# A change to a kernel

A Trainium2 kernel in raw Bass. Each change is traced through the code before it is run; then its result is given, and at the end why.

## The inputs

From the reference program:

~~~python
kernel_name = 'mk_lm_tower_d1_tok_ids256_r4_29c906'
~~~

The reference program's inputs, by name, type and shape:

~~~text
x: int32 [8, 512]
L0_tok_token_emb: float32 [8000, 64]
L0_tok_instr_emb: float32 [1024, 64]
L0_tok_arg_emb: float32 [1024, 64]
L0_tok_gamma: float32 [64]
L0_tok_beta: float32 [64]
L0_attn_Wcq: float32 [64, 96]
L0_attn_q_norm_w: float32 [96]
L0_attn_Wq_nope: float32 [96, 512]
L0_attn_Wq_rope: float32 [96, 1024]
L0_attn_Wckv: float32 [64, 32]
L0_attn_kv_norm_w: float32 [32]
L0_attn_Wk_nope: float32 [32, 512]
L0_attn_Wv: float32 [32, 512]
L0_attn_Wk_rope: float32 [64, 64]
L0_attn_W_imp: float32 [64, 1]
L0_attn_Wsel_k: float32 [64, 1536]
L0_attn_Wsel_v: float32 [64, 512]
L0_attn_Wwin_k: float32 [64, 1536]
L0_attn_Wwin_v: float32 [64, 512]
L0_attn_Wgate: float32 [64, 3]
L0_attn_Wproj: float32 [512, 64]
L0_ffn_router_w: float32 [8, 64]
L0_ffn_w1: float32 [8, 64, 64]
L0_ffn_b1: float32 [8, 64]
L0_ffn_w2: float32 [8, 64, 64]
L0_ffn_b2: float32 [8, 64]
~~~

## The kernel

This version passes the check below. Parts that the changes do not touch are left out, as marked.

~~~python
import concourse.bass as bass
from concourse import mybir
from contextlib import ExitStack
B, T, C = 8, 512, 64
P = 128
NT = T // P
TILES = B * NT
NH, NOPE, ROPE, VD = 16, 32, 64, 32
HD = NOPE + ROPE
CQ, CKV = 96, 32
KEEP = 128
QW = NOPE + ROPE + NOPE
LAT = CQ + CKV + ROPE
LATP = LAT + NOPE
NE = 8
# ... lines 16 to 24 stand in the diff
        "L0_attn_Wsel_k", "L0_attn_Wsel_v", "L0_attn_Wwin_k", "L0_attn_Wwin_v", "L0_attn_Wgate",
        "L0_attn_Wproj", "L0_ffn_router_w", "L0_ffn_w1", "L0_ffn_b1", "L0_ffn_w2", "L0_ffn_b2"]
def tower(nc, d, out):
    fp32, bf16, fp16, i32 = mybir.dt.float32, mybir.dt.bfloat16, mybir.dt.float16, mybir.dt.int32
    ALU, ACT, AX = mybir.AluOpType, mybir.ActivationFunctionType, mybir.AxisListType
    ds = bass.ds
    ctx = ExitStack()
    with ctx:
        def sb(name, shape, dt=fp32):
            return ctx.enter_context(nc.sbuf_tensor(name, shape, dt))
# ... lines 35 to 38 left out
        cst = sb("cst", [P, K_END])
        ident = cst[:, K_ID:K_ID + P]
# ... lines 41 to 47 stand in the diff
        gamma_b = sb("gamma_b", [P, C])
# ... lines 49 to 65 left out
        rwT = sb("rwT", [P, NE])
# ... lines 67 to 77 stand in the diff
        lat_all = sb("lat_all", [P, TILES, LATP])
# ... lines 79 to 85 stand in the diff
        st = sb("st", [P, 6, 2 * TILES])
        vall = sb("vall", [P, 9, NH * VD])
        oT = sb("oT", [P, 4, T])
# ... lines 89 to 97 left out
        lat_b = sb("lat_b", [P, NT, LATP])
        xn_b = sb("xn_b", [P, NT, C])
        xnT_b = sb("xnT_b", [P, T])
# ... lines 101 to 120 left out
        ksT = [sb(f"ksT{i}", [P, KEEP]) for i in range(2)]
# ... lines 122 to 129 left out
        osum = sb("osum", [P, NT, VD])
# ... lines 131 to 138 stand in the diff
        O = ps("O", [P, 512])
        X = ps("X", [P, 512])
        s = {n: sem(n) for n in [
# ... lines 142 to 149 left out
            "scores_ready", "max_ready", "probs_ready", "pT_psum", "pT_hi", "pT_sb", "pv_done", "comb_done",
# ... lines 151 to 157 stand in the diff
            def __init__(self, eng, name):
                self.eng, self.sem, self.n = eng, s[name], 0
            def link(self, ins):
                ins.then_inc(self.sem, 1)
                self.n += 1
                self.eng.wait_ge(self.sem, self.n)
        VBANK = [S[0][:, 0:512], S[0][:, 512:1024], S[1][:, 0:512], S[1][:, 512:1024]]
        ZT = PT[:, 7 * P:8 * P]
        TBANK = [X[0:C, :], S[0][0:C, 0:512]]
        LEAD = ["cq", "k1", "qp0", "qp1", "sel", "kp0", "kp1", "qT0", "kT0", "sT0", "qT1"]
# ... lines 168 to 172 left out
        def xbase(b):
            return b * NX + len(LEAD)
# ... lines 175 to 177 left out
        def _(sp):
            def ld(dst, src, name):
                sp.dma_start(dst, src).then_inc(s[name], 16)
# ... lines 181 to 204 left out
            ld(rwT[0:C], d["c_rwT"], w)
            for c in range(4):
# ... lines 207 to 217 stand in the diff
                sp.dma_start(lat_b[:], lat_all[:, ds(b * NT, NT), :]).then_inc(s["ld_lat"], 16)
                sp.dma_start(xn_b[:], xn_all[:, ds(b * NT * C, NT * C)].rearrange("p (t c) -> p t c", t=NT)).then_inc(s["ld_lat"], 16)
            def load_ranks(b):
                sp.dma_start(rank_b[:], rankT[:, ds(b, 1), :].rearrange("p a t -> p (a t)")).then_inc(s["ld_rank"], 16)
# ... lines 222 to 225 left out
            sp.wait_ge(s["phaseA"], 1)
            load_ranks(0)
            with sp.Fori(0, B - 1) as b:
                sp.wait_ge(s["x_ready"], xbase(b) + x_lead("sel") + 1)
                load_latents(b + 1)
# ... lines 231 to 236 stand in the diff
                sp.dma_start(out_v[ds(b, 1)].rearrange("a p t c -> (a p) t c"),
                             h_all[:, ds(b * NT * C, NT * C)].rearrange("p (t c) -> p t c", t=NT)).then_inc(s["stored"], 16)
            sp.wait_ge(s["stored"], 16 * B)
        @block.gpsimd
        def _(g):
            ch = Chain(g, "pool_chain")
            g.memset(ones[:], 1.0).then_inc(s["kconst"], 1)
            g.memset(wknBD[:], 0.0).then_inc(s["kconst"], 1)
            g.memset(wimp[:], 0.0).then_inc(s["kconst"], 1)
            for i in range(2):
                g.memset(kk[i][:, :, 0:NOPE], 0.0).then_inc(s["kconst"], 1)
            g.memset(lat_all[:, :, LAT:LATP], 0.0).then_inc(s["kconst"], 1)
            for i in range(2):
# ... lines 250 to 255 stand in the diff
                for t in range(NT):
# ... lines 257 to 263 left out
            hf, hb = ROPE // 2, B // 2
# ... lines 265 to 300 left out
                g.tensor_tensor(o_b[:, :, ds(hh * VD, VD)], osum[:], obr[par][:, :, 2, :], ALU.add).then_inc(s["osum_done"], 1)
# ... lines 302 to 313 left out
            rope_k(0, 0, 0, xbase(0) + x_lead("kp0"))
# ... lines 315 to 326 stand in the diff
                split_values(1, b, NH - 1)
# ... lines 328 to 330 left out
                rope_q(1, b + 1, 1, xbase(b + 1) + x_lead("qp1"))
# ... lines 332 to 341 stand in the diff
                return nc.scalar.activation(dst, src, ACT.Copy)
            act.sem_inc(s["x_evac"], 1)
            act.sem_inc(s["probs_ready"], 2)
# ... lines 345 to 382 left out
            def probs(u, t, b, U):
                n1, n2, n3 = kblocks(t)
                par = u % 2
                act.wait_ge(s["max_ready"], U + 1)
                act.wait_ge(s["pT_psum"], U + 1)
                for k, (lo, n) in enumerate(((0, n1), (4 * P, n2), (5 * P, n3))):
# ... lines 389 to 395 stand in the diff
                act.wait_ge(s["pv_done"], U + 1)
                for lo, n in ((0, n1), (4 * P, P + n3)):
# ... lines 398 to 405 stand in the diff
                        evac(kwT[1 - p][:], X[:, 0:T], xb + x_index(0, "kT"))
# ... lines 407 to 410 left out
                    if t == 3 and last < 1:
                        evac(qT[p][:], X[:, 0:T], xb + x_index(0, "qT"))
# ... lines 413 to 425 stand in the diff
            def lead(kinds, i, nxt):
# ... lines 427 to 441 left out
                def attended(c):
                    act.wait_ge(s["oT_psum"], (b - 1) * 4 + c + 1)
                    copy(oT[:, c, :], PT[:, 0:512]).then_inc(s["oT_act"], 1)
# ... lines 445 to 459 left out
            for i in range(7):
                lead(LEAD, i, 0)
# ... lines 462 to 471 stand in the diff
            with act.Fori(0, B - 1) as b:
                heads(b)
# ... lines 474 to 516 stand in the diff
            ch = Chain(dve, "dve_chain")
            L = ch.link
            dve.sem_inc(s["comb_done"], 1)
            dve.sem_inc(s["pT_sb"], 1)
            dve.sem_inc(s["ffn_hs"], 4)
# ... lines 522 to 588 left out
            def bc(ap, shape):
                return ap.to_broadcast(shape)
# ... lines 591 to 598 left out
            def layernorm(dst, src, k, n0=0, n1=TILES):
                n = n1 - n0
                s3, d3, q3 = (x[:, n0 * C:n1 * C].rearrange("p (n c) -> p n c", c=C) for x in (src, dst, scr))
                m = st[:, 4, 0:n]
                L(v.tensor_reduce(m, s3, op=ALU.add, axis=AX.X))
                L(v.tensor_scalar(m, m, 1.0 / C, None, ALU.mult))
                L(v.tensor_tensor(d3, s3, bc(m.unsqueeze(2), [P, n, C]), ALU.subtract))
                L(v.tensor_tensor(q3, d3, d3, ALU.mult))
                L(v.tensor_reduce(st[:, 0, 0:n], q3, op=ALU.add, axis=AX.X))
                ins = v.tensor_scalar(st[:, 0, 0:n], st[:, 0, 0:n], 1.0 / C, 1e-5, ALU.mult, ALU.add)
                ins.then_inc(s["var_ready"], 1)
                rsqrt(n, k)
                return v.tensor_tensor(d3, d3, bc(st[:, 2, 0:n].unsqueeze(2), [P, n, C]), ALU.mult)
# ... lines 612 to 625 left out
                v.tensor_scalar(st[:, 0, TILES:], st[:, 5, TILES:], 1.0 / CKV, 1e-6, ALU.mult, ALU.add).then_inc(s["var_ready"], 1)
# ... lines 627 to 705 left out
                                ALU.mult).then_inc(s["comb_done"], 1)
# ... lines 707 to 713 stand in the diff
                    if nxt is not None and last == 1 and t == 1:
# ... lines 715 to 719 left out
                    if last < 2 or t < 1:
# ... lines 721 to 726 stand in the diff
                        value(b + 1, (t - 2) * 2 + 1)
# ... lines 728 to 732 left out
            def attended(b, c):
                dve.wait_ge(s["oT_psum"], b * 4 + c + 1)
                v.tensor_copy(oT[:, c, :], PT[:, 512:1024]).then_inc(s["oT_dve"], 1)
# ... lines 736 to 738 left out
                v.tensor_tensor(hb, O[:, 0:NT * C], hb, ALU.add).then_inc(s["h_done"], 1)
# ... lines 740 to 756 left out
            split_selected(0, xbase(0) + x_lead("sel"))
# ... lines 758 to 766 stand in the diff
                mark_selected(b + 1)
                nxt = xbase(b + 1) - len(LEAD)
# ... lines 769 to 827 stand in the diff
                    dve.wait_ge(s["ffn_gelu"], b * 4 + c + 1)
# ... lines 829 to 843 stand in the diff
            pe.sem_inc(s["pv_done"], 2)
            pe.sem_inc(s["pT_psum"], 2)
# ... lines 846 to 866 left out
            def transposes(name, sb_name, b_lo=0, b_hi=B, behind_evac=None):
                for b in range(b_lo, b_hi):
                    if b >= 2:
                        pe.wait_ge(s[sb_name], b - 1)
                    for t in range(NT):
                        n_ = (b * NT + t) * C
                        last = tp(TBANK[b % 2][:, t * P:(t + 1) * P], xn_all[:, n_:n_ + C], ident)
                    last.then_inc(s[name], 1)
                    if behind_evac is not None and b >= 1:
                        pe.wait_ge(s[sb_name], b)
                        behind_evac(b - 1)
# ... lines 878 to 963 left out
            def scores(u, t, par, U):
                pe.wait_ge(s["probs_ready"], U + 1)
                z = S[u % 2]
                n1, n2, n3 = kblocks(t)
                q = qT[par][:, t * P:(t + 1) * P]
# ... lines 969 to 979 stand in the diff
                    last = tp(PT[:, lo:lo + P], src[:, lo:lo + P], ident)
                last.then_inc(s["pT_psum"], 1)
            def values(u, t, p, U, first):
                pe.wait_ge(s["pT_sb"], U + 2)
# ... lines 984 to 987 left out
                for k, (blocks, v0) in enumerate((([0, 1, 2, 3][:t + 1], 0), ([4], 8),
# ... lines 989 to 991 left out
                    for j, (i, c, a) in enumerate(parts):
                        last = mm(o, w[:, c, blocks[i] * P:(blocks[i] + 1) * P],
# ... lines 994 to 1000 stand in the diff
# ... lines 1001 to 1011 left out
                    if last < 2 or t < 1:
                        if t == 1:
                            pe.wait_ge(s["x_evac"], xb + x_index(0, "kT") + 2)
# ... lines 1015 to 1021 stand in the diff
                    values(u, t, p, U + t, H)
# ... lines 1023 to 1035 left out
                def attended(c):
                    if c >= 2:
                        pe.wait_ge(s[["oT_act", "oT_dve"][c % 2]], (b - 1) * 2 + 1)
                    for t in range(NT):
                        last = tp(PT[:, (c % 2) * 512 + t * P:(c % 2) * 512 + (t + 1) * P], o_b[:, t, c * P:(c + 1) * P], ident)
                    last.then_inc(s["oT_psum"], 1)
# ... lines 1042 to 1068 left out
            def project(b, H):
                pe.wait_ge(s["comb_done"], H + 1)
                pe.wait_ge(s["oT_act"], b * 2 + 2)
                pe.wait_ge(s["oT_dve"], b * 2 + 2)
                for t in range(NT):
# ... lines 1074 to 1083 stand in the diff
            pe.wait_ge(s["rank_ready"], 1)
# ... lines 1085 to 1094 left out
            with pe.Fori(0, B - 1) as b:
                heads(b)
                nxt = xbase(b + 1) - len(LEAD)
                for p in range(2):
# ... lines 1099 to 1148 stand in the diff
                    if c == 3:
                        last.then_inc(s["ffn_y"], 1)
                    if more:
                        weights(b + 1, c)
            def back(b, first=False):
                pe.wait_ge(s["ffn_yT"], b + 1)
                if not first:
                    pe.wait_ge(s["ffn_out1"], b)
                pe.nop(nofuse=True)
# ... lines 1158 to 1187 stand in the diff
    c[:, K_ID:K_ID + P] = np.eye(P)
# ... lines 1189 to 1193 left out
    for col, tab in ((K_COS, np.cos(ang)), (K_SIN, np.sin(ang))):
        for t in range(5):
# ... lines 1196 to 1202 stand in the diff
        pair[e, e // 2, e % 2] = 1.0
# ... lines 1204 to 1222 left out
~~~

## The check

Each version is built for the chip and then run in the instruction-level simulator with its race detector on. The run must end, and the outputs must be finite and agree with the reference within bounds. A version can fail by a data race, a semaphore race, a deadlock, NaN or inf, wrong values, a read of memory that it has not written, or a refusal by the build. The simulator fills memory that was never written with NaN and refuses most reads of bytes that still belong to an earlier tile. The race detector takes semaphore waits and drains, with what follows from them, as order. Queue order serves between TensorE's matmuls and transposes, except in the row-tile case below; on another engine it does not order a compute instruction's write after an earlier compute instruction's read, whatever the distance. It also counts as data races, when nothing orders them, two engines on one PSUM bank and 32-partition quadrant, reads included; two matmuls from different row tiles of one tiling mode into one bank and quadrant; and two Pool instructions in which different Q7 cores both read or both write the same 16 partitions, the cores being counted from each operand's start partition. A wait on an engine's compute instruction covers its earlier compute instructions. Most reads of SBUF or PSUM bytes last written under another tensor's name are refused, padding included.

## Change 1, to the kernel above

~~~diff
--- before.py
+++ after.py
@@ -16,9 +16,8 @@
 NEXT_ID = 5
 NEG = -3.0e38
 PARTS = [(0, 4), (4, 6), (6, B)]
-PARTS_FFN = [(0, 5), (5, B)]
 PSCALE = 2.0 ** 15
-K_ID, K_MASK, K_COS, K_SIN, K_IOTA, K_TRI, K_END = 0, 128, 384, 704, 1024, 1152, 1216
+K_ID, K_MASK, K_COS, K_SIN, K_IOTA, K_DESC, K_END = 0, 128, 384, 704, 1024, 1152, 1164
 ARGS = ["x", "L0_tok_token_emb", "L0_tok_instr_emb", "L0_tok_arg_emb", "L0_tok_gamma", "L0_tok_beta",
         "L0_attn_Wcq", "L0_attn_q_norm_w", "L0_attn_Wq_nope", "L0_attn_Wq_rope", "L0_attn_Wckv",
         "L0_attn_kv_norm_w", "L0_attn_Wk_nope", "L0_attn_Wv", "L0_attn_Wk_rope", "L0_attn_W_imp",
@@ -41,7 +40,8 @@
         cos5 = cst[:, K_COS:K_COS + 5 * ROPE].rearrange("p (t r) -> p t r", t=5)
         sin5 = cst[:, K_SIN:K_SIN + 5 * ROPE].rearrange("p (t r) -> p t r", t=5)
         iota_row = cst[:, K_IOTA:K_IOTA + P]
-        tri = cst[:, K_TRI:K_TRI + NE * NE].rearrange("p (a b) -> p a b", a=NE)
+        desc = cst[:, K_DESC:K_DESC + NE]
+        mhalf = cst[:, K_DESC + NE:K_DESC + NE + NT]
         mask_w = cst[:, K_MASK:K_MASK + 2 * P]
         mask_c = sb("mask_c", [P, T])
         ones = sb("ones", [P, P])
@@ -67,11 +67,14 @@
         w1 = sb("w1", [P, 2, 2, C])
         w2 = sb("w2", [P, NE // 2, C])
         b1 = sb("b1", [P, NE // 2])
-        b2 = sb("b2", [3 * NE, C])
-        b2_rest = sb("b2_rest", [3 * NE, C])
-        b2_parts = sb("b2_parts", [3 * NE, 3, P], bf16)
-        pairsel_in = sb("pairsel_in", [3 * NE, NE // 2, P])
-        pairsel = sb("pairsel", [3 * NE, NE // 2, P], bf16)
+        b2 = sb("b2", [P, C])
+        b2_rest = sb("b2_rest", [P, C])
+        b2_parts = sb("b2_parts", [P, 3, P], bf16)
+        pairsel_in = sb("pairsel_in", [P, NE // 2, P])
+        pairsel = sb("pairsel", [P, NE // 2, P], bf16)
+        bst = sb("bst", [P, NT, 6])
+        lnmv = sb("lnmv", [P, NT, 2])
+        lnr = sb("lnr", [P, NT])
         h_all = sb("h_all", [P, TILES * C])
         xn_all = sb("xn_all", [P, TILES * C])
         xnT_all = sb("xnT_all", [P, B * T])
@@ -79,7 +82,11 @@
         gl_all = sb("gl_all", [P, TILES, 3])
         gate_all = sb("gate_all", [P, B, 3])
         rankT = sb("rankT", [P, B, NT])
-        cT_all = lat_all[0:3 * NE].rearrange("p n c -> p (n c)")[:, 0:B * T // 2].bitcast(bf16)
+        lat_f = lat_all[:].rearrange("p n c -> p (n c)")
+        cT_all = lat_f[:, 0:3 * T // 2].bitcast(bf16)
+        cparts = lat_f[:, 1024:1024 + 3 * T].rearrange("p (g t k) -> p g t k", g=3, t=NT)
+        cpart_b = lat_f[:, 2560:2560 + TILES * NE // 2].bitcast(bf16).rearrange("p (n e) -> p n e", e=NE)
+        route = [lat_f[:, 3072 + i * TILES * NE:3072 + (i + 1) * TILES * NE].rearrange("p (n e) -> p n e", e=NE) for i in range(6)]
         big = sb("big", [P, 3, TILES * C])
         cur = big[:, 0, :]
         scr = big[:, 1:3, :].rearrange("p a n -> p (a n)")
@@ -131,8 +138,7 @@
         hT = [vall[:, i, :] for i in range(4)]
         hs = [vall[:, 4 + i, :] for i in range(4)]
         yT = vall[0:C, 8, :]
-        cparts = lat_b[:].rearrange("p t c -> p (t c)")[:, 0:TILES * 3 * NE].rearrange("p (n a e) -> p n a e", n=TILES, a=3)
-        cpart_b = lat_all[:].rearrange("p n c -> p (n c)")[:, B * T // 2:B * T // 2 + TILES * NE // 2].bitcast(bf16).rearrange("p (n e) -> p n e", e=NE)
+        logits = lat_f[:, 2816:2816 + TILES * NE]
         y1 = [o_b[:, i, 0:NT * C] for i in range(2)]
         S = [ps(f"S{i}", [P, 1024]) for i in range(2)]
         PT = ps("PT", [P, 1024])
@@ -151,7 +157,8 @@
             "coef_chain", "osum_part", "osum_done",
             "x_ready", "x_evac", "rope_tmp", "rope_q", "rope_k",
             "oT_psum", "oT_act", "oT_dve", "attn_psum", "h_done",
-            "t2_psum", "t2_sb", "rl_psum", "rexp_in", "rexp_out", "comb_ready", "pairsel_ready", "cT_psum", "cT_sb",
+            "ld_ffn", "ln_chain", "ln_stats", "ln_pool", "xn_row", "t2_psum", "t2_sb", "t2_up", "xn_kept", "rl_psum", "rl_sb",
+            "rexp_in", "rexp_out", "comb", "part_chain", "comb_ready", "pairsel_ready", "cT_psum", "cT_sb",
             "ffn_h", "ffn_gelu", "ffn_cb", "ffn_hs", "ffn_y", "ffn_yT", "ffn_back", "ffn_out1", "ffn_out", "stored"]}
         block = ctx.enter_context(nc.Block())
         class Chain:
@@ -207,11 +214,14 @@
                 ld(w1[(c % 2) * C:(c % 2) * C + C, c // 2], d["L0_ffn_w1"][2 * c:2 * c + 2].rearrange("e i o -> i e o"), w)
             ld(w2[:], d["L0_ffn_w2"].rearrange("(c e) i o -> (e i) c o", e=2), w)
             ld(b1[:], d["c_b1T"], w)
-            for i in range(3):
-                ld(b2[i * NE:(i + 1) * NE, :], d["L0_ffn_b2"], w)
-                ld(pairsel_in[i * NE:(i + 1) * NE], d["c_pair"].rearrange("e (c m) -> e c m", c=NE // 2), w)
             sp.wait_ge(s["kconst"], 3)
             ld(wimp[0:C, B - 1:B], d["L0_attn_W_imp"], "ld_wimp")
+            sp.wait_ge(s["kconst"], 8)
+            for g_ in range(4):
+                for i in range(3):
+                    r = 32 * g_ + i * NE
+                    ld(b2[r:r + NE, :], d["L0_ffn_b2"], "ld_ffn")
+                    ld(pairsel_in[r:r + NE], d["c_pair"].rearrange("e (c m) -> e c m", c=NE // 2), "ld_ffn")
             sp.wait_ge(s["lat_done"], 2)
             sp.wait_ge(s["xnT_sb"], B)
             def load_latents(b):
@@ -231,6 +241,12 @@
                 load_ranks(b + 1)
                 sp.wait_ge(s["x_ready"], xbase(b) + x_index(NH - 3, "kp") + 1)
                 load_rows(b + 1)
+            for b in range(B - 1):
+                sp.wait_ge(s["xn_row"], b + 2)
+                sp.dma_start(xn_all[:, b * NT * C:(b + 1) * NT * C].rearrange("p (t c) -> p t c", t=NT), xn_b[:]).then_inc(s["xn_kept"], 16)
+                sp.wait_ge(s["rl_psum"], b + 1)
+                for half in range(2):
+                    sp.dma_start(xnT_all[half * C:half * C + C, b * T:(b + 1) * T], xnT_b[0:C]).then_inc(s["t2_up"], 16)
             out_v = out.rearrange("b (t p) c -> b p t c", p=P)
             with sp.Fori(0, B) as b:
                 sp.wait_ge(s["ffn_out"], b + 1)
@@ -250,6 +266,11 @@
                 g.memset(vh[i][:, 0, :, VD:VD + 1], 1.0).then_inc(s["ones_col"], 1)
                 g.memset(vh[i][:, 1, :, VD:VD + 1], 0.0).then_inc(s["ones_col"], 1)
             g.sem_inc(s["osum_done"], 2)
+            g.memset(b2[:], 0.0).then_inc(s["kconst"], 1)
+            g.memset(pairsel_in[:], 0.0).then_inc(s["kconst"], 1)
+            g.sem_inc(s["xn_row"], 1)
+            g.sem_inc(s["xn_kept"], 16)
+            g.sem_inc(s["t2_up"], 32)
             g.wait_ge(s["idx_ready"], 1)
             tables = [d["L0_tok_token_emb"], d["L0_tok_instr_emb"], d["L0_tok_arg_emb"]]
             for b in range(B):
@@ -315,12 +336,48 @@
             rope_q(1, 0, 1, xbase(0) + x_lead("qp1"))
             rope_k(1, 0, 1, xbase(0) + x_lead("kp1"))
             split_first(0)
-            def heads(b):
+            def normalise(i, x3):
+                g.wait_ge(s["ln_stats"], i + 1)
+                g.wait_ge(s["xn_kept"], i * 16 + 16)
+                g.nop(nofuse=True)
+                h3 = h_all[:, ds(i * (NT * C), NT * C)].rearrange("p (t c) -> p t c", t=NT)
+                g.tensor_scalar(lnr[:], lnmv[:, :, 1], 1e-5, None, ALU.add).then_inc(s["ln_pool"], 1)
+                g.tensor_tensor(x3, h3, lnmv[:, :, 0:1].to_broadcast([P, NT, C]), ALU.subtract).then_inc(s["ln_pool"], 1)
+                g.wait_ge(s["ln_pool"], i * 3 + 2)
+                g.tensor_tensor(lnr[:], lnr[:], mhalf, ALU.pow).then_inc(s["ln_pool"], 1)
+                g.wait_ge(s["ln_pool"], i * 3 + 3)
+                g.tensor_tensor(x3, x3, lnr[:].unsqueeze(2).to_broadcast([P, NT, C]), ALU.mult).then_inc(s["xn_row"], 1)
+            def weight_parts(b_lo, b_hi, k):
+                n = slice(b_lo * NT, b_hi * NT)
+                c, w = route[0][:, n], route[5][:, n]
+                cb = cpart_b[:, n]
+                def place(i):
+                    for gr in range(3):
+                        lo, hi = max(b_lo, (0, 4, 7)[gr]), min(b_hi, (4, 7, 8)[gr])
+                        if lo < hi:
+                            for t in range(NT):
+                                j = 32 * (lo - (0, 4, 7)[gr]) + i * NE
+                                o = cparts[:, gr, t, 32 * (lo - (0, 4, 7)[gr]):32 * (hi - (0, 4, 7)[gr])]
+                                last = g.tensor_copy(o.rearrange("p (b k) -> p b k", k=32)[:, :, i * NE:(i + 1) * NE],
+                                                     w.rearrange("p (b t) e -> p b t e", t=NT)[:, lo - b_lo:hi - b_lo, t, :])
+                    return last
+                g.wait_ge(s["comb"], k)
+                for i in range(3):
+                    ch.link(g.tensor_copy(cb, c))
+                    ch.link(g.tensor_copy(w, cb))
+                    last = place(i)
+                    if i < 2:
+                        last = g.tensor_tensor(c, c, w, ALU.subtract)
+                        ch.link(last)
+                last.then_inc(s["comb_ready"], 1)
+            def heads(b, rows=False):
                 with g.Fori(0, NH // 2 - 1) as hp:
                     for par in range(2):
                         split_values(1 - par, b, hp * 2 + (par + 1))
                         rope_q(par, b, hp * 2 + (par + 2), xbase(b) + hp * 8 + x_index(par, "qp"))
                         rope_k(par, b, hp * 2 + (par + 2), xbase(b) + hp * 8 + x_index(par, "kp"))
+                        if rows and par == 0:
+                            normalise(hp, xn_b[:])
                         branch_sum(par, b, hp * 2 + par)
             with g.Fori(0, B - 1) as b:
                 heads(b)
@@ -332,10 +389,22 @@
                 branch_sum(1, b, NH - 1)
                 rope_k(1, b + 1, 1, xbase(b + 1) + x_lead("kp1"))
                 split_first(b + 1)
-            heads(B - 1)
+            g.wait_ge(s["ld_ffn"], 16 * 24)
+            ch.link(g.memset(b2_parts[:], 0.0))
+            ch.link(g.tensor_copy(b2_parts[:, 0, 0:C], b2[:]))
+            ch.link(g.tensor_tensor(b2_rest[:], b2[:], b2_parts[:, 0, 0:C], ALU.subtract))
+            ch.link(g.tensor_copy(b2_parts[:, 1, 0:C], b2_rest[:]))
+            g.tensor_tensor(b2_parts[:, 2, 0:C], b2_rest[:], b2_parts[:, 1, 0:C], ALU.subtract)
+            g.memset(lat_f[:, 1024:1024 + 3 * T], 0.0)
+            ch.link(g.tensor_copy(pairsel[:], pairsel_in[:]))
+            g.sem_inc(s["pairsel_ready"], 1)
+            heads(B - 1, True)
             split_values(1, B - 1, NH - 1)
             branch_sum(0, B - 1, NH - 2)
+            weight_parts(0, B - 1, 1)
             branch_sum(1, B - 1, NH - 1)
+            normalise(B - 1, xn_all[:, (B - 1) * NT * C:].rearrange("p (t c) -> p t c", t=NT))
+            weight_parts(B - 1, B, 2)
         @block.scalar
         def _(act):
             def copy(dst, src):
@@ -389,7 +458,7 @@
                     last = nc.scalar.activation(pr[par][:, lo:lo + n], S[par][:, lo:lo + n], ACT.Exp,
                                                 bias=negm[par][:, k:k + 1], scale=-1.0)
                 last.then_inc(s["probs_ready"], 1)
-            def take_hi(u, t, U, keys=None):
+            def take_hi(u, t, U, keys=None, rows=None):
                 par = u % 2
                 n1, n2, n3 = kblocks(t)
                 act.wait_ge(s["pT_psum"], U + 3)
@@ -398,8 +467,16 @@
                     last = nc.scalar.activation(pT[par][:, 0, lo:lo + n], PT[:, lo:lo + n], ACT.Copy, scale=PSCALE)
                     if lo > 0 and keys is not None:
                         last = copy(keys, ZT)
+                    if rows is not None and t == 1 and lo == 0:
+                        act.wait_ge(s["t2_up"], rows * 32 + 32)
+                        last = copy(xnT_b[0:C, 0:2 * P], PT[0:C, 2 * P:4 * P])
+                    if rows is not None and t == 2:
+                        i = 2 if lo == 0 else 3
+                        last = copy(xnT_b[0:C, i * P:(i + 1) * P], PT[0:C, 3 * P:4 * P] if lo == 0 else ZT[0:C])
+                    if rows is not None and t == 0 and lo == 0:
+                        last = copy(logits[:, ds(rows * (NT * NE), NT * NE)], PT[:, P:P + NT * NE])
                     last.then_inc(s["pT_hi"], 1)
-            def turn(b, U, xb, p, last, nxt=None):
+            def turn(b, U, xb, p, last, nxt=None, rows=None):
                 for t in range(NT):
                     u = p * NT + t
                     if t == 0 and last < 2:
@@ -413,13 +490,19 @@
                     if nxt is not None and last in (1, 2):
                         lead(LEAD[:7], (t - 1 if last == 1 else t + 3), nxt)
                     if last < 2 or t < 3:
-                        take_hi(u + 1, (t + 1) % NT, U + t + 1, ksT[1 - p][:] if t == 0 and last < 2 else None)
+                        take_hi(u + 1, (t + 1) % NT, U + t + 1, ksT[1 - p][:] if t == 0 and last < 2 else None, rows)
                     if nxt is not None and last == 2 and t >= 2:
                         if t == 2:
                             act.wait_ge(s["v_split"], b * NH + NH)
                         value(b + 1, (t - 2) * 2)
                     if last < 2 or t < 1:
                         probs(u + 3, (t + 3) % NT, b, U + t + 3)
+                    if last == 1 and nxt is None and t == 1:
+                        route_exp(0, B - 1, 1)
+            def route_exp(b_lo, b_hi, k):
+                act.wait_ge(s["rexp_in"], k)
+                e = route[0][:, b_lo * NT:b_hi * NT]
+                nc.scalar.activation(e, e, ACT.Exp).then_inc(s["rexp_out"], 1)
             def value(b, i):
                 act.wait_ge(s["v_psum"], b * 9 + i + 1)
                 copy(vall[:, i, :], VBANK[i % 4]).then_inc(s["v_act"], 1)
@@ -462,10 +545,11 @@
             value(0, 0)
             value(0, 2)
             behind(0, 0, 0, True)
-            def heads(b):
+            def heads(b, rows=False):
                 with act.Fori(0, NH // 2 - 1) as hp:
                     for p in range(2):
-                        turn(b, b * (NH * NT) + hp * 8 + p * NT, xbase(b) + hp * 8 + p * 4, p, 0)
+                        turn(b, b * (NH * NT) + hp * 8 + p * NT, xbase(b) + hp * 8 + p * 4, p, 0,
+                             rows=hp if rows and p == 1 else None)
             def last_heads(b, nxt):
                 for p in range(2):
                     turn(b, b * (NH * NT) + (NH - 2 + p) * NT, xbase(b) + (NH - 2 + p) * 4, p, 1 + p, nxt)
@@ -474,43 +558,42 @@
                 nxt = xbase(b + 1) - len(LEAD)
                 last_heads(b, nxt)
                 behind(b + 1, nxt, (b + 1) * (NH * NT), False)
-            heads(B - 1)
+            heads(B - 1, True)
             last_heads(B - 1, None)
-            for c in range(0, 4, 2):
-                act.wait_ge(s["oT_psum"], (B - 1) * 4 + c + 1)
-                copy(oT[:, c, :], PT[:, 0:512]).then_inc(s["oT_act"], 1)
-            for b in range(B):
-                for i, (b_lo, b_hi) in enumerate(PARTS_FFN):
-                    if b == (0, 2)[i]:
-                        act.wait_ge(s["var_ready"], 2 * len(PARTS) + 2 + i)
-                        n = (b_hi - b_lo) * NT
-                        nc.scalar.activation(st[:, 1, 0:n], st[:, 0, 0:n], ACT.Sqrt).then_inc(s["std_ready"], 1)
-                act.wait_ge(s["t2_psum"], b + 1)
-                copy(xnT_all[0:C, b * T:(b + 1) * T], TBANK[b % 2])
-                copy(xnT_all[C:P, b * T:(b + 1) * T], TBANK[b % 2]).then_inc(s["t2_sb"], 1)
-            act.wait_ge(s["rexp_in"], 1)
-            nc.scalar.activation(scr[:, 0:TILES * NE], scr[:, 0:TILES * NE], ACT.Exp).then_inc(s["rexp_out"], 1)
-            for b in range(B):
-                act.wait_ge(s["cT_psum"], b + 1)
-                copy(cT_all[:, b * T:(b + 1) * T], PT[0:3 * NE, (b % 2) * 512:(b % 2) * 512 + 512]).then_inc(s["cT_sb"], 1)
             def gelus(b):
                 for c in range(4):
                     act.wait_ge(s["ffn_h"], b * 4 + c + 1)
                     act.wait_ge(s["ffn_hs"], b * 4 + c + 1)
                     nc.scalar.activation(hT[c], S[c // 2][:, (c % 2) * 512:(c % 2) * 512 + 512], ACT.Gelu,
                                          bias=b1[:, c:c + 1]).then_inc(s["ffn_gelu"], 1)
-            def take_y(b, first):
+            def take_y(b):
                 act.wait_ge(s["ffn_y"], b + 1)
-                if not first:
+                if b > 0:
                     act.wait_ge(s["ffn_back"], b)
                 copy(yT, O[0:C, :]).then_inc(s["ffn_yT"], 1)
+            def take_weights(k, rows):
+                act.wait_ge(s["cT_psum"], k + 1)
+                copy(cT_all[0:rows, k * T:(k + 1) * T], X[0:rows, :]).then_inc(s["cT_sb"], 1)
+            def last_rows():
+                act.wait_ge(s["t2_psum"], 1)
+                copy(xnT_all[0:C, (B - 1) * T:], X[0:C, :])
+                copy(xnT_all[C:P, (B - 1) * T:], X[0:C, :]).then_inc(s["t2_sb"], 1)
             gelus(0)
-            gelus(1)
-            take_y(0, True)
-            with act.Fori(0, B - 2) as b:
-                gelus(b + 2)
-                take_y(b + 1, False)
-            take_y(B - 1, False)
+            for c in range(0, 4, 2):
+                act.wait_ge(s["oT_psum"], (B - 1) * 4 + c + 1)
+                copy(oT[:, c, :], PT[:, 0:512]).then_inc(s["oT_act"], 1)
+            take_weights(0, P)
+            take_weights(1, P)
+            for b in range(B):
+                if b < B - 1:
+                    gelus(b + 1)
+                take_y(b)
+                if b == 0:
+                    last_rows()
+                if b == 2:
+                    route_exp(B - 1, B, 2)
+                if b == 5:
+                    take_weights(2, 32)
         @block.vector
         def _(dve):
             v = nc.vector
@@ -707,7 +790,53 @@
             def value(b, i):
                 dve.wait_ge(s["v_psum"], b * 9 + i + 1)
                 v.tensor_copy(vall[:, i, :], VBANK[i % 4]).then_inc(s["v_dve"], 1)
-            def turn(b, H, p, last, nxt=None):
+            def row_stats(i):
+                dve.wait_ge(s["xn_row"], i + 1)
+                for t in range(NT):
+                    last = v.bn_stats(bst[:, t, :], h_all[:, ds(i * (NT * C) + t * C, C)])
+                last.then_inc(s["ln_chain"], 1)
+                dve.wait_ge(s["ln_chain"], i + 1)
+                dve.nop(nofuse=True)
+                for t in range(NT):
+                    last = v.bn_aggr(lnmv[:, t, :], bst[:, t, :])
+                last.then_inc(s["ln_stats"], 1)
+            def choose(b_lo, b_hi, step, k):
+                n0, n1 = b_lo * NT, b_hi * NT
+                n = n1 - n0
+                e, w, oh1, e2, oh2 = (route[i][:, n0:n1] for i in range(5))
+                m, r, m2, f = (st[:, i, 0:n] for i in range(4))
+                def wide(x):
+                    return bc(x.unsqueeze(2), [P, n, NE])
+                def first_of(oh, x, top):
+                    L(v.tensor_tensor(w, x, wide(top), ALU.is_equal))
+                    L(v.tensor_tensor(w, w, bc(desc.unsqueeze(1), [P, n, NE]), ALU.mult))
+                    L(v.tensor_reduce(f, w, op=ALU.max, axis=AX.X))
+                    L(v.tensor_tensor(oh, w, wide(f), ALU.is_equal))
+                if step == 0:
+                    lg = logits[:, n0 * NE:n1 * NE].rearrange("p (n e) -> p n e", e=NE)
+                    L(v.tensor_reduce(m, lg, op=ALU.max, axis=AX.X))
+                    v.tensor_tensor(e, lg, wide(m), ALU.subtract).then_inc(s["rexp_in"], 1)
+                if step == 1:
+                    dve.wait_ge(s["rexp_out"], k)
+                    L(v.tensor_reduce(m, e, op=ALU.add, axis=AX.X))
+                    L(v.reciprocal(r, m))
+                    L(v.tensor_tensor(e, e, wide(r), ALU.mult))
+                    L(v.tensor_reduce(m, e, op=ALU.max, axis=AX.X))
+                if step == 2:
+                    first_of(oh1, e, m)
+                if step == 3:
+                    L(v.scalar_tensor_tensor(e2, oh1, -2.0, e, ALU.mult, ALU.add))
+                    L(v.tensor_reduce(m2, e2, op=ALU.max, axis=AX.X))
+                if step == 4:
+                    first_of(oh2, e2, m2)
+                if step == 5:
+                    v.tensor_tensor(m, m, m2, ALU.add)
+                    L(v.tensor_tensor(oh1, oh1, oh2, ALU.add))
+                    v.tensor_scalar(m, m, 1e-12, None, ALU.max)
+                    L(v.tensor_tensor(e, e, oh1, ALU.mult))
+                    L(v.reciprocal(r, m))
+                    v.tensor_tensor(e, e, wide(r), ALU.mult).then_inc(s["comb"], 1)
+            def turn(b, H, p, last, nxt=None, rows=None):
                 U = H * NT
                 for t in range(NT):
                     u = p * NT + t
@@ -721,6 +850,12 @@
                         maxima(u + 3, (t + 3) % NT, U + t + 3)
                     if last < 2 or t < 3:
                         take_lo(u + 1, (t + 1) % NT, U + t + 1)
+                    if rows is not None and t == 1:
+                        row_stats(rows)
+                    if nxt is None and last == 1:
+                        choose(0, B - 1, t, 1)
+                    if nxt is None and last == 2 and t < 2:
+                        choose(0, B - 1, t + 4, 1)
                     if nxt is not None and last == 2 and t >= 2:
                         if t == 2:
                             dve.wait_ge(s["v_split"], H + 1)
@@ -758,9 +893,9 @@
             value(0, 1)
             value(0, 3)
             behind(0, 0, True)
-            def heads(b):
+            def heads(b, rows=False):
                 with dve.Fori(0, NH // 2 - 1) as hp:
-                    turn(b, b * NH + hp * 2, 0, 0)
+                    turn(b, b * NH + hp * 2, 0, 0, rows=hp if rows else None)
                     turn(b, b * NH + hp * 2 + 1, 1, 0)
             with dve.Fori(0, B - 1) as b:
                 heads(b)
@@ -769,59 +904,14 @@
                 turn(b, b * NH + (NH - 2), 0, 1, nxt)
                 turn(b, b * NH + (NH - 1), 1, 2, nxt)
                 behind(b + 1, (b + 1) * (NH * NT), False)
-            heads(B - 1)
+            heads(B - 1, True)
             turn(B - 1, B * NH - 2, 0, 1)
             turn(B - 1, B * NH - 1, 1, 2)
             attended(B - 1, 1)
             attended(B - 1, 3)
             residual(B - 1)
             dve.wait_ge(s["h_done"], B)
-            for i, (b_lo, b_hi) in enumerate(PARTS_FFN):
-                layernorm(xn_all, h_all, 2 * len(PARTS) + 2 + i, b_lo * NT, b_hi * NT).then_inc(s["xn_ready"], 1)
-            n = TILES * NE
-            e3 = scr[:, 0:n].rearrange("p (n e) -> p n e", e=NE)
-            c3 = scr[:, n:2 * n].rearrange("p (n e) -> p n e", e=NE)
-            big4 = big[:, 0, :].rearrange("p (n a e) -> p n a e", n=TILES, a=NE)
-            eq4 = big[:, 2, :].rearrange("p (n a e) -> p n a e", n=TILES, a=NE)
-            m = st[:, 4, 0:TILES]
-            r3 = st[:, 5, 0:TILES]
-            dve.wait_ge(s["rl_psum"], B)
-            l3 = PT[:, 0:n].rearrange("p (n e) -> p n e", e=NE)
-            L(v.tensor_reduce(m, l3, op=ALU.max, axis=AX.X))
-            v.tensor_tensor(e3, l3, bc(m.unsqueeze(2), [P, TILES, NE]), ALU.subtract).then_inc(s["rexp_in"], 1)
-            dve.wait_ge(s["rexp_out"], 1)
-            L(v.tensor_reduce(m, e3, op=ALU.add, axis=AX.X))
-            L(v.reciprocal(r3, m))
-            L(v.tensor_tensor(e3, e3, bc(r3.unsqueeze(2), [P, TILES, NE]), ALU.mult))
-            for a_ in range(NE):
-                mine = bc(e3[:, :, a_:a_ + 1], [P, TILES, NE])
-                v.tensor_tensor(big4[:, :, a_, :], e3, mine, ALU.is_gt)
-                last = v.tensor_tensor(eq4[:, :, a_, :], e3, mine, ALU.is_equal)
-            L(last)
-            for a_ in range(NE):
-                last = v.tensor_tensor(eq4[:, :, a_, :], eq4[:, :, a_, :], bc(tri[:, a_:a_ + 1, :], [P, TILES, NE]), ALU.mult)
-            L(last)
-            L(v.tensor_tensor(big[:, 0, :], big[:, 0, :], big[:, 2, :], ALU.add))
-            L(v.tensor_reduce(c3, big4, op=ALU.add, axis=AX.X))
-            L(v.tensor_scalar(c3, c3, 2.0, None, ALU.is_lt))
-            L(v.tensor_tensor(c3, c3, e3, ALU.mult))
-            L(v.tensor_reduce(m, c3, op=ALU.add, axis=AX.X))
-            L(v.tensor_scalar(m, m, 1e-12, None, ALU.max))
-            L(v.reciprocal(r3, m))
-            L(v.tensor_tensor(c3, c3, bc(r3.unsqueeze(2), [P, TILES, NE]), ALU.mult))
-            for i in range(2):
-                L(v.tensor_copy(cpart_b, c3))
-                L(v.tensor_copy(cparts[:, :, i, :], cpart_b))
-                last = v.tensor_tensor(c3 if i == 0 else cparts[:, :, 2, :], c3, cparts[:, :, i, :], ALU.subtract)
-                if i == 0:
-                    L(last)
-            last.then_inc(s["comb_ready"], 1)
-            L(v.memset(b2_parts[:], 0.0))
-            L(v.tensor_copy(b2_parts[:, 0, 0:C], b2[:]))
-            L(v.tensor_tensor(b2_rest[:], b2[:], b2_parts[:, 0, 0:C], ALU.subtract))
-            L(v.tensor_copy(b2_parts[:, 1, 0:C], b2_rest[:]))
-            v.tensor_tensor(b2_parts[:, 2, 0:C], b2_rest[:], b2_parts[:, 1, 0:C], ALU.subtract)
-            v.tensor_copy(pairsel[:], pairsel_in[:]).then_inc(s["pairsel_ready"], 1)
+            row_stats(B - 1)
             def expert_scale(b):
                 for c in range(4):
                     dve.wait_ge(s["ffn_cb"], b * 4 + c + 1)
@@ -829,15 +919,27 @@
                     v.tensor_tensor(hs[c], hT[c], PT[:, (c % 2) * 512:(c % 2) * 512 + 512], ALU.mult).then_inc(s["ffn_hs"], 1)
             def finish(b, y):
                 dve.wait_ge(s["ffn_back"], b + 1)
-                v.tensor_tensor(y, X[:, 0:NT * C], xn_all[:, ds(b * (NT * C), NT * C)], ALU.add).then_inc(s["ffn_out1"], 1)
+                v.tensor_tensor(y, X[:, 0:NT * C], xn_all[:, b * (NT * C):(b + 1) * (NT * C)], ALU.add).then_inc(s["ffn_out1"], 1)
                 dve.wait_ge(s["ffn_out1"], b + 1)
-                hb = h_all[:, ds(b * (NT * C), NT * C)]
+                hb = h_all[:, b * (NT * C):(b + 1) * (NT * C)]
                 v.tensor_tensor(hb, y, hb, ALU.add).then_inc(s["ffn_out"], 1)
             expert_scale(0)
-            with dve.Fori(0, B - 1) as b:
-                expert_scale(b + 1)
-                finish(b, y1[0])
-            finish(B - 1, y1[1])
+            for b in range(B):
+                if b < B - 1:
+                    expert_scale(b + 1)
+                if b == 0:
+                    dve.wait_ge(s["rl_psum"], B)
+                    L(v.tensor_copy(logits[:, (B - 1) * NT * NE:], X[:, 0:NT * NE]))
+                    dve.sem_inc(s["rl_sb"], 1)
+                if b == 1:
+                    choose(B - 1, B, 0, 2)
+                if b == 3:
+                    for i in range(1, 4):
+                        choose(B - 1, B, i, 2)
+                if b == 4:
+                    choose(B - 1, B, 4, 2)
+                    choose(B - 1, B, 5, 2)
+                finish(b, y1[b % 2])
         @block.tensor
         def _(pe):
             mm, tp = nc.tensor.matmul, nc.tensor.transpose
@@ -969,11 +1071,27 @@
                 mm(z[:, 0:n1], q, k1T[:, 0:n1], start=True, stop=True)
                 mm(z[:, 4 * P:5 * P], q, ksT[par][:], start=True, stop=True)
                 mm(z[:, 5 * P:5 * P + n3], q, kwT[par][:, (t + 1) * P - n3:(t + 1) * P], start=True, stop=True).then_inc(s["scores_ready"], 1)
-            def turn_probs(u, t, U, keys=None):
+            def turn_rows(i, block):
+                return tp(PT[0:C, block * P:(block + 1) * P], xn_b[:, i, :], ident)
+            def turn_probs(u, t, U, keys=None, rows=None):
                 pe.wait_ge(s["probs_ready"], U + 3)
                 pe.wait_ge(s["pT_sb"], U + 1)
                 n1, n2, n3 = kblocks(t)
                 src = pr[u % 2]
+                if rows is not None and t == 1:
+                    pe.wait_ge(s["xn_row"], rows + 2)
+                    pe.nop(nofuse=True)
+                    turn_rows(0, 2)
+                    turn_rows(1, 3)
+                if rows is not None and t in (0, 2):
+                    pe.nop(nofuse=True)
+                if rows is not None and t == 2:
+                    turn_rows(2, 3)
+                    turn_rows(3, 7)
+                if rows is not None and t == 0:
+                    for i in range(NT):
+                        last = mm(PT[:, P + i * NE:P + (i + 1) * NE], xnT_b[:, i * P:(i + 1) * P], rwT[:], start=True, stop=True)
+                    last.then_inc(s["rl_psum"], 1)
                 if keys is not None:
                     tp(ZT, kk[keys][:, 4, :], ident)
                 for lo in list(range(0, n1, P)) + list(range(4 * P, 5 * P + n3, P)):
@@ -994,7 +1112,7 @@
                                   vh[p][:, a, v0 + i, :],
                                   start=(j == 0), stop=(j == len(parts) - 1))
                 last.then_inc(s["pv_done"], 1)
-            def turn(h, H, xb, p, last, b=None, nxt=None):
+            def turn(h, H, xb, p, last, b=None, nxt=None, rows=None):
                 U = H * NT
                 for t in range(NT):
                     u = p * NT + t
@@ -1015,7 +1133,9 @@
                             pe.wait_ge(s["pT_hi"], 2 * U + 4)
                         scores(u + 3, (t + 3) % NT, p if t < 1 else 1 - p, U + t + 3)
                     if last < 2 or t < 3:
-                        turn_probs(u + 1, (t + 1) % NT, U + t + 1, 1 - p if t == 0 and last < 2 else None)
+                        turn_probs(u + 1, (t + 1) % NT, U + t + 1, 1 - p if t == 0 and last < 2 else None, rows)
+                    if nxt is None and last == 2 and t in (1, 2):
+                        hidden(0, (2 * t - 2, 2 * t - 1))
                     if nxt is not None and last == 2 and t >= 2:
                         value(b, (t - 2) * 2)
                         value(b, (t - 2) * 2 + 1)
@@ -1074,10 +1194,23 @@
                     for c in range(4):
                         last = mm(O[:, t * C:(t + 1) * C], oT[:, c, t * P:(t + 1) * P], wproj[:, c, :], start=(c == 0), stop=(c == 3))
                 last.then_inc(s["attn_psum"], 1)
-            def heads(b):
+            def heads(b, rows=False):
                 with pe.Fori(0, NH // 2 - 1) as hp:
                     for p in range(2):
-                        turn(hp * 2 + p, b * NH + hp * 2 + p, xbase(b) + hp * 8 + p * 4, p, 0)
+                        turn(hp * 2 + p, b * NH + hp * 2 + p, xbase(b) + hp * 8 + p * 4, p, 0,
+                             rows=hp if rows and p == 1 else None)
+            def hidden(b, chunks=(0, 1, 2, 3), between=None):
+                if 0 in chunks and b < B - 1:
+                    pe.wait_ge(s["t2_up"], 32 * (b + 2))
+                for c in chunks:
+                    if b > 0:
+                        pe.wait_ge(s["ffn_gelu"], b * 4 + (c - 3))
+                    pe.nop(nofuse=True)
+                    half = slice((c % 2) * C, (c % 2) * C + C)
+                    mm(S[c // 2][:, (c % 2) * 512:(c % 2) * 512 + 512], w1[half, c // 2].rearrange("i e o -> i (e o)"),
+                       xnT_all[half, b * T:(b + 1) * T], start=True, stop=True).then_inc(s["ffn_h"], 1)
+                    if c == 1 and between is not None:
+                        between()
             pe.wait_ge(s["wqk_split"], 2)
             for kind in LEAD[:4]:
                 lead(kind, 0, 0)
@@ -1099,50 +1232,46 @@
                     turn(NH - 2 + p, b * NH + (NH - 2 + p), xbase(b) + (NH - 2 + p) * 4, p, 1 + p, b + 1, nxt)
                 behind(b + 1, nxt, (b + 1) * NH, False)
                 pe.wait_ge(s["h_done"], b + 1)
-            heads(B - 1)
+            heads(B - 1, True)
             for p in range(2):
                 turn(NH - 2 + p, B * NH - 2 + p, xbase(B - 1) + (NH - 2 + p) * 4, p, 1 + p)
-            pe.wait_ge(s["osum_done"], B * NH + 2)
-            pe.wait_ge(s["pT_sb"], B * NH * NT + 1)
-            for c in range(4):
+            def part_rows(b):
+                k = (0, 4, 7)[sum(b >= e for e in (4, 7))]
+                return slice(32 * (b - k), 32 * (b - k) + 3 * NE), slice((0, 1, 2)[(0, 4, 7).index(k)] * T, (0, 1, 2)[(0, 4, 7).index(k)] * T + T)
+            def turn_weights(k, rows):
+                for t in range(NT):
+                    last = tp(X[0:rows, t * P:(t + 1) * P], cparts[:, k, t, 0:rows], ident)
+                last.then_inc(s["cT_psum"], 1)
+            def attended(c):
                 if c >= 2:
                     pe.wait_ge(s[["oT_act", "oT_dve"][c % 2]], (B - 1) * 2 + 1)
                 for t in range(NT):
                     last = tp(PT[:, (c % 2) * 512 + t * P:(c % 2) * 512 + (t + 1) * P], o_b[:, t, c * P:(c + 1) * P], ident)
                 last.then_inc(s["oT_psum"], 1)
-            project(B - 1, B * NH)
-            pe.wait_ge(s["h_done"], B)
-            pe.wait_ge(s["x_evac"], xbase(B) - len(LEAD) + 1)
-            def router(b):
-                for n_ in range(b * NT, b * NT + NT):
-                    last = mm(PT[:, n_ * NE:(n_ + 1) * NE], xnT_all[:, n_ * P:(n_ + 1) * P], rwT[:], start=True, stop=True)
+            def last_rows():
+                pe.wait_ge(s["xn_row"], B + 1)
+                for t in range(NT):
+                    last = tp(X[0:C, t * P:(t + 1) * P], xn_all[:, ((B - 1) * NT + t) * C:((B - 1) * NT + t + 1) * C], ident)
+                last.then_inc(s["t2_psum"], 1)
+            def last_router():
+                pe.wait_ge(s["t2_sb"], 1)
+                for t in range(NT):
+                    n_ = (B - 1) * NT + t
+                    last = mm(X[:, t * NE:(t + 1) * NE], xnT_all[:, n_ * P:(n_ + 1) * P], rwT[:], start=True, stop=True)
                 last.then_inc(s["rl_psum"], 1)
-            for i, (b_lo, b_hi) in enumerate(PARTS_FFN):
-                pe.wait_ge(s["xn_ready"], len(PARTS) + 1 + i)
-                transposes("t2_psum", "t2_sb", b_lo, b_hi, router)
-            pe.wait_ge(s["t2_sb"], B)
-            router(B - 1)
-            def hidden(b, waits=True, between=None):
-                for c in range(4):
-                    if waits:
-                        pe.wait_ge(s["ffn_gelu"], b * 4 + (c - 3))
-                        pe.nop(nofuse=True)
-                    half = slice((c % 2) * C, (c % 2) * C + C)
-                    mm(S[c // 2][:, (c % 2) * 512:(c % 2) * 512 + 512], w1[half, c // 2].rearrange("i e o -> i (e o)"),
-                       xnT_all[half, b * T:(b + 1) * T], start=True, stop=True).then_inc(s["ffn_h"], 1)
-                    if c == 1 and between is not None:
-                        between()
             def weights(b, c):
                 pe.wait_ge(s["ffn_hs"], b * 4 + c + 3)
                 pe.nop(nofuse=True)
-                mm(PT[:, (c % 2) * 512:(c % 2) * 512 + 512], pairsel[:, c, :], cT_all[:, ds(b * T, T)],
+                r, n = part_rows(b)
+                mm(PT[:, (c % 2) * 512:(c % 2) * 512 + 512], pairsel[r, c, :], cT_all[r, n],
                    start=True, stop=True).then_inc(s["ffn_cb"], 1)
             def outputs(b, first, more=True):
                 if not first:
                     pe.wait_ge(s["ffn_yT"], b)
                     pe.nop(nofuse=True)
+                r, n = part_rows(b)
                 for i in range(3):
-                    mm(O[:], b2_parts[:, i, :], cT_all[:, ds(b * T, T)], start=(i == 0), stop=(i == 2))
+                    mm(O[:], b2_parts[r, i, :], cT_all[r, n], start=(i == 0), stop=(i == 2))
                 for c in range(4):
                     pe.wait_ge(s["ffn_hs"], b * 4 + c + 5)
                     last = mm(O[0:C, :], w2[:, c, :], hs[c], start=False, stop=True, skip_group_check=True)
@@ -1158,30 +1287,47 @@
                 for t in range(NT):
                     last = tp(X[:, t * C:(t + 1) * C], yT[:, t * P:(t + 1) * P], cst[0:C, 0:C])
                 last.then_inc(s["ffn_back"], 1)
-            hidden(0, False)
+            pe.wait_ge(s["osum_done"], B * NH + 2)
+            pe.wait_ge(s["pT_sb"], B * NH * NT + 1)
+            attended(0)
+            attended(1)
+            pe.wait_ge(s["x_evac"], xbase(B) - len(LEAD) + 1)
             pe.wait_ge(s["comb_ready"], 1)
-            for b in range(B):
-                if b >= 2:
-                    pe.wait_ge(s["cT_sb"], b - 1)
-                for t in range(NT):
-                    last = tp(PT[0:3 * NE, (b % 2) * 512 + t * P:(b % 2) * 512 + (t + 1) * P],
-                              cparts[:, b * NT + t].rearrange("p a e -> p (a e)"), ident)
-                last.then_inc(s["cT_psum"], 1)
-            pe.wait_ge(s["cT_sb"], B)
+            pe.nop(nofuse=True)
+            turn_weights(0, P)
+            attended(2)
+            attended(3)
+            pe.wait_ge(s["cT_sb"], 1)
+            turn_weights(1, P)
+            project(B - 1, B * NH)
+            pe.wait_ge(s["cT_sb"], 2)
             pe.wait_ge(s["pairsel_ready"], 1)
             for c in range(4):
                 weights(0, c)
             hidden(1)
+            pe.wait_ge(s["h_done"], B)
             outputs(0, True)
-            hidden(2, between=lambda: back(0, True))
+            last_rows()
+            def first_back():
+                last_router()
+                pe.wait_ge(s["rl_sb"], 1)
+                back(0, True)
+            hidden(2, between=first_back)
             outputs(1, False)
-            for b in range(B - 3):
-                hidden(b + 3, between=lambda: back(b + 1))
-                outputs(b + 2, False)
+            for b in range(3, B):
+                hidden(b, between=lambda: back(b - 2))
+                if b == B - 1:
+                    pass
+                outputs(b - 1, False)
+                if b == B - 2:
+                    pe.wait_ge(s["comb_ready"], 2)
+                    pe.wait_ge(s["ffn_out1"], B - 3)
+                    pe.nop(nofuse=True)
+                    turn_weights(2, 32)
             back(B - 2)
             outputs(B - 1, False, False)
             back(B - 1)
-N_W = 33
+N_W = 27
 def _constants():
     import numpy as np
     c = np.zeros((P, K_END), np.float32)
@@ -1196,7 +1342,8 @@
             rows = tab[(t % NT) * P:(t % NT) * P + P]
             c[:, col + t * ROPE:col + (t + 1) * ROPE] = np.concatenate([rows, rows], 1)
     c[:, K_IOTA:K_IOTA + P] = np.arange(P)
-    c[:, K_TRI:K_TRI + NE * NE] = (np.arange(NE)[None, :] < np.arange(NE)[:, None]).astype(np.float32).reshape(-1)
+    c[:, K_DESC:K_DESC + NE] = NE - np.arange(NE)
+    c[:, K_DESC + NE:K_DESC + NE + NT] = -0.5
     pos = np.tile(np.arange(T, dtype=np.float32), (B, 1))
     pair = np.zeros((NE, NE // 2, 2, P // 2), np.float32)
     for e in range(NE):
~~~

### Trace

1. The diff, hunk by hunk.
- Constants: `K_TRI` becomes `K_DESC`, with `desc` (8 columns) and `mhalf` (4), so 1152+12=1164.
- `b2`, `b2_parts` and `pairsel` grow to 128 partitions; `bst`, `lnmv` and `lnr` are new.
- Views of `lat_all`: `cT_all` 0..768, `cparts` 1024..2560, `cpart_b` 2560..2688, `logits` 2816..3072, `route` 3072..4608.
- SP: 24 `ld_ffn` loads, then `xn_kept` and `t2_up` copies.
- Pool: memsets, `normalise`, `weight_parts`.
- ACT: row and logit copies in `take_hi`, `route_exp`, `take_weights`, `last_rows`.
- DVE: `row_stats`, `choose`.
- PE: `turn_rows`, a router inside block 7, `hidden(0)` inside head 15, weights from three groups in bank X, and a new FFN loop.

2. Load counts. The old code had 6 loads of `b2` and `pairsel_in` under `w`; 33-6=27 matches `N_W`. The new loop issues 4*3*2=24, and Pool waits `16 * 24`. The memsets of both tensors raise `kconst` to 8 before SP's wait for 8, so the padding rows hold zeros.

3. Does `lat_all` reuse hit live data? Block 7 sits at 28*224=6272 and up, above 4608. The other blocks' loads precede block 7's Pool work. Every view carries the tensor's own name.

4. Row normalisation in block 7. `xn_row` starts at 1. `row_stats(0)` waits for 1, `normalise(0)` for `ln_stats` 1 and `xn_kept` 16, and PE's t=1 for `xn_row` 2. Can `lnr` be rewritten while the earlier multiply reads it? `row_stats(i)` waits `xn_row` i+1, which that multiply raises, and Pool waits on `ln_stats` i+1. For i=7, `xn_kept` needs 128 = 16+7*16. `ln_pool` takes 3 per block with `xn_row` separate: subtract and add make 3i+2, pow makes 3i+3. The counts fit.

5. PT blocks. With t=1 the probabilities fill blocks 0,1 and rows use 2,3. With t=2 rows use 3 and 7, and the key transpose takes 7 only at t=1. With t=0 the logits take columns 128..160. The ACT copies precede their `pT_hi` increment. `xnT_b` is rewritten after `t2_up` rows*32+32, which follows `rl_psum`. Whether the heads' key matmuls still read `xnT_b` in block 7, and what its upper half holds, stands in omitted lines; no verdict rests on that.

6. `hidden(0)` in head 15. At t=1 it writes S[0] after `probs_ready` U+5, that is three probabilities done (2 were preset), u=6 included. At t=2 it writes S[1] after U+6, u=7 included. Readers are finished. `t2_up` 64 covers the upload of block 0.

7. Routing. `choose` step 0 raises `rexp_in`; ACT answers after head 14's t=1; step 1 waits. DVE issues its maxima before that wait, so ACT can arrive. In step 5 the unlinked `m` updates are each covered by the following `L`. Pool chains `cb`, `w` and `c`. No loop of waits appears.

8. Row tiles. `weights(b,c)` contracts 24 rows starting at 32*(b-k). The previous user of its PT bank is index 4b+c-2; the wait 4b+c+3, minus the preset 4, means 4b+c-1 scalings done, that one included. O is guarded by `ffn_yT`. The row-tile question closes.

9. X early in the FFN: `turn_weights(0)`, wait `cT_sb` 1, `turn_weights(1)`, wait `cT_sb` 2. Then `last_rows`, wait `t2_sb` 1, the last router, wait `rl_sb` 1, `back(0)`. Each reader is awaited before the next write.

10. X late, loop b=6. PE runs `outputs(5)`, waits `comb_ready` 2 and `ffn_out1` 5 (finishes 0..4, so DVE has left X), then `turn_weights(2, 32)` writes X[0:32] and raises `cT_psum` to 3. ACT at b=5 runs `gelus(6)`, `take_y(5)` (raising `ffn_yT` to 6), then `take_weights(2, 32)`, which reads X[0:32], writes `cT_all[0:32, 1024:1536]` and raises `cT_sb` to 3.

11. Who waits for `cT_sb` 3? Loop b=7: `hidden(7)` c=0 and c=1 wait `ffn_gelu` 25 and 26, both from `gelus(6)`, before ACT's copy. Then `back(5)` waits `ffn_yT` 6 and `ffn_out1` 5. The first is raised by `take_y(5)`, one instruction before the copy; the second is DVE's. So `back(5)` transposes into X[:, 0:256], all four quadrants, with nothing ordering it after ACT's read of X[0:32]. The Trainium skill's PSUM page has any two engines in one bank and quadrant at once as a collision.

12. Is `cT_all` itself guarded? After `hidden(7)` stands `if b == B - 1:` with only `pass`. Then `outputs(6)` issues `weights(7, 0)`, which reads `cT_all[0:24, 1024:1536]`. It waits `ffn_hs` 31, i.e. 27 scalings, needing `ffn_gelu` 27, still from `gelus(6)`. Later chunks need gelu 28 and then 29; `gelus(7)` follows the copy on ACT, so c=2 onward is covered, but c=0 and c=1 are not. The only printed `cT_sb` waits are 1 and 2. This is an unordered read after write in SBUF.

13. Does a hang come before that? `comb` 2 is raised by DVE at b=4, after `expert_scale(5)`; its `rexp_out` 2 comes from ACT at b=2. Pool then gives `comb_ready` 2. PE reaches the racy stretch.

14. Ranking: the missing order on ACT's third weight copy (X against `back(5)`, `cT_all` against `weights(7, 0)`) holds whatever the timing, since no wait joins them. Stale weights would follow only if the timing slips. Pool's `ALU.pow` is a smaller build risk. The forecast is a data race.

Verdict before the run: it fails with a data race (chance of passing: 4 in 100).

### Result

The version failed with a data race.

~~~text
PsumBankConflict: PSUM bank conflict (core 0): Activation READ(X) and the earlier PE WRITE(X) both use PSUM bank 7, partitions 0-31, and nothing orders them: the earlier instruction is PE instruction #16982 and engine Activation is only synchronized with PE instructions through #16976.
Prior Instruction I-5644 :  PE Matmult out=[dt.float32@X_set+192:[[512, 128], [1, 64]]] in=[dt.float32@cst_set:[[1164, 64], [1, 64]], dt.float32@vall_set+4480:[[4608, 64], [1, 128]]] start_tensor_calc=True stop_tensor_calc=True is_transpose=True tile_size=(64, 128) tile_position=(0, 0)  update:S[ffn_back]++1
Current Instruction I-1927 : ACT Activation wait:S[cT_psum]>=3 out=[dt.bfloat16@lat_all_set+1024:[[14336, 32], [1, 512]]] in=[dt.float32@X_set:[[512, 32], [1, 512]], 0, 1, 0] func=ActivationFunctionType.Copy  update:S[cT_sb]++1
~~~

## Trying a fix

Steps 11 and 12 found it. PE #16982 is a transpose of `back(5)`; the Activation read waiting for `cT_psum` 3 is `take_weights(2, 32)`. One wait for `cT_sb` 3 before `hidden(7)` orders both `back(5)` and `weights(7, 0)`; at the printed `pass` it would miss `back(5)`.

~~~diff
--- before.py
+++ after.py
@@ -1316,7 +1316,7 @@
             outputs(1, False)
             for b in range(3, B):
+                if b == B - 1:
+                    pe.wait_ge(s["cT_sb"], 3)
                 hidden(b, between=lambda: back(b - 2))
-                if b == B - 1:
-                    pass
                 outputs(b - 1, False)
                 if b == B - 2:
~~~

The third copy raises `cT_sb` to 3, so its X read and `cT_all` write precede `back(5)` and block 7's weights. No cycle appears: `gelus(6)` needs `hidden(6)` and scalings through 24, `take_y(5)` needs `outputs(5)` and `back(4)`, and the copy needs `turn_weights(2, 32)`, all issued earlier. `hidden(7)` keeps its `nop`. The remaining risk is a value error or a later race that the stop hid; a pass is likely. Chance of passing: 90 in 100.

The patched version passed the check.

The run confirms that the wait for `cT_sb` 3 removes the conflict and that no deadlock or later fault follows in the simulator; the patched version was not run on a chip. The patch cures the fault. It gives up the overlap of ACT's third weight copy with the first two matmuls of `hidden(7)`. The same wait inside the `between` call, just before `back(5)`, would keep that overlap and still precede `weights(7, 0)`; that placement was not run.

## Why change 1 failed

The deciding rule is in the check's text and on the Trainium skill's PSUM page: TensorE and ScalarE must not touch one bank and quadrant unordered.

A chip can be harmed: where `take_y(5)` is the last step that both engines need, its `ffn_yT` frees PE just as the copy starts, and the skill page gives a collision error and wrong data for accesses that overlap; a copy that came later would read `yT`'s transpose as weights in columns 0 to 255 (not run).

The old kernel transposed the weights in `PT` and then waited `pe.wait_ge(s["cT_sb"], B)`.

The trace in hindsight. Step 11 decided it, and its recount holds. The second fault of step 12, `weights(7, 0)` and `weights(7, 1)` reading `cT_all` after 27 and 28 scalings, is not in the message; the patched version closes it with the same wait. The build doubt about `ALU.pow` in step 14 is settled, since the simulator ran. Step 5 rested on the left-out `kblocks` for the probability blocks, and left the key matmuls' use of `xnT_b` open; the patched version drew no complaint there.

To carry over. When one up-front batch of PSUM evacuations is split into groups and the last is moved into a pipelined loop, check that the producer waits for each group's own evacuation, or for something ordered after it, before it next writes that bank or reads the evacuated copy. A wait met by the reader engine's preceding instruction does not cover it.
